# A change to a kernel

A Trainium2 kernel in raw Bass. Each change is traced through the code before it is run; then its result is given, and at the end why.

## The inputs

The reference program's inputs, by name, type and shape:

~~~text
x: float32 [100000, 128]
src: int32 [50000]
dst: int32 [50000]
edge_attr_16: float32 [50000, 16]
edge_weight: float32 [50000]
L0_gnn_Ws: float32 [3, 128, 128]
L0_gnn_bs: float32 [3, 128]
L0_gnn_gammas: float32 [3, 128]
L0_gnn_betas: float32 [3, 128]
L1_gnn_wpool1: float32 [128, 128]
L1_gnn_bpool1: float32 [128]
L1_gnn_wself1: float32 [128, 128]
L1_gnn_weve1: float32 [128, 128]
L1_gnn_wconv1: float32 [2]
L1_gnn_bconv1: float32 [1]
L1_gnn_bias1: float32 [128]
L1_gnn_wpool2: float32 [128, 128]
L1_gnn_bpool2: float32 [128]
L1_gnn_wself2: float32 [128, 128]
L1_gnn_weve2: float32 [128, 128]
L1_gnn_wconv2: float32 [2]
L1_gnn_bconv2: float32 [1]
L1_gnn_bias2: float32 [128]
L2_gnn_W1_l: float32 [128, 128]
L2_gnn_W1_r: float32 [128, 128]
L2_gnn_b1: float32 [128]
L2_gnn_W2_l: float32 [128, 128]
L2_gnn_W2_r: float32 [128, 128]
L2_gnn_b2: float32 [128]
L3_gnn_Wl: float32 [128, 128]
L3_gnn_bl: float32 [128]
L3_gnn_Wr: float32 [128, 128]
L3_gnn_br: float32 [128]
L3_gnn_We: float32 [16, 128]
L3_gnn_att: float32 [4, 32]
L3_gnn_bias: float32 [128]
L3_gnn_gamma: float32 [128]
L3_gnn_beta: float32 [128]
~~~

## The kernel

This version passes the check below. Parts that the changes do not touch are left out, as marked.

~~~python
from contextlib import ExitStack
import concourse.bass as bass
from concourse import mybir
F32 = mybir.dt.float32
I32 = mybir.dt.int32
U8 = mybir.dt.uint8
ALU = mybir.AluOpType
ACT = mybir.ActivationFunctionType
AX = mybir.AxisListType
P = 128
D = 128
T = 8
H = 4
CH = P * T
HALF = CH // 2
BN_EPS = 1e-5
LN_EPS = 1e-5
BIG = 3.0e38
FAR = 1 << 20
class Shapes:
    def __init__(self, n_nodes, n_edges):
        self.n, self.e = n_nodes, n_edges
        self.node_chunks = -(-n_nodes // CH)
        self.edge_chunks = -(-n_edges // CH)
        self.edge_tiles = self.edge_chunks * T
        self.edges_padded = self.edge_chunks * CH
        self.node_pairs, self.edge_pairs = self.node_chunks // 2, self.edge_chunks // 2
        assert self.node_chunks % 2 == 0 and self.edge_chunks % 2 == 1 and self.edge_pairs > 2
        self.last_nodes = n_nodes - (self.node_chunks - 1) * CH
        assert self.last_nodes % T == 0 and n_nodes < FAR
        self.last_rows = self.last_nodes // T
    def rows(self, c):
# ... lines 33 to 42 stand in the diff
        step(c, c % 2, c // 2)
def node_rows(t, c, sh):
    if isinstance(c, int):
        part = t[c * CH:c * CH + sh.rows(c) * T, :]
    else:
        part = t[bass.ds(c * CH, CH), :]
    return part.rearrange("(p j) f -> p j f", j=T)
class Phase:
    def __init__(self, nc, name):
        self.nc, self.name, self.stack, self.sems = nc, name, ExitStack(), []
    def __enter__(self):
        self.stack.__enter__()
        return self
    def __exit__(self, *a):
        self.nc.clear_and_free_semaphores(self.sems)
        self.nc.all_engine_barrier()
        return self.stack.__exit__(*a)
    def sb(self, name, shape, dt=F32):
# ... lines 61 to 88 left out
def load_constants(nc, a, k):
# ... lines 90 to 100 left out
    rows = {"gcn_b0": a["L0_gnn_bs"][0], "gcn_b1": a["L0_gnn_bs"][1], "gcn_b2": a["L0_gnn_bs"][2],
# ... lines 102 to 105 left out
    with Phase(nc, "const") as ph:
# ... lines 107 to 123 left out
        loads += [(k[n][:, :], w.partition_broadcast(P)) for n, w in rows.items()]
# ... lines 125 to 194 left out
def index_tables(nc, a, k, dram, sh):
    groups = -(-sh.edge_tiles // P)
    tail = sh.edge_tiles - (groups - 1) * P
    with Phase(nc, "index") as ph:
# ... lines 199 to 212 left out
        with nc.Block() as block:
# ... lines 214 to 262 left out
            def _(pe):
                pe.wait_ge(calc, 6)
                for i, (n, _) in enumerate(order):
                    for g in range(groups):
                        rows = P if g < groups - 1 else tail
                        mm = pe.transpose(bank[i][:, g * P:g * P + rows], flts[n][0:rows, g, :], k["ident"][0:rows, 0:rows])
                    mm.then_inc(in_psum, 1)
def degrees(nc, a, k, dram, sh):
# ... lines 271 to 273 left out
    real = sh.e - (sh.edge_chunks - 1) * CH
    in_slot = [(sh.edge_chunks + 1) // 2, sh.edge_chunks // 2]
    with Phase(nc, "deg") as ph:
# ... lines 277 to 309 left out
        with nc.Block() as block:
            @block.sync
            def _(sp):
                sp.wait_ge(constants_set, 3)
                def step(c, b, q):
                    if used_before(c, 2):
                        sp.wait_ge(masked, c - 1)
                    at = c * CH
                    sp.dma_start(dst_all[b][:, :], dram["dst_padded"][bass.ds(at, CH + 1)].partition_broadcast(P)).then_inc(dst_in[b], 16)
                    if used_before(c, 2):
                        sp.wait_ge(summed, c - 1)
                    n = real if isinstance(c, int) and c == sh.edge_chunks - 1 else CH
                    sp.dma_start(pairs[b][0:1, 0:n], a["edge_weight"][bass.ds(at, n)].partition_broadcast(1)).then_inc(ew_in[b], 16)
                sweep(sp, sh.edge_chunks, sh.edge_chunks - 1, step)
# ... lines 324 to 338 left out
            def _(act):
                act.wait_ge(constants_set, 3)
                with act.Fori(0, sh.node_chunks) as c:
# ... lines 342 to 345 left out
            def _(pe):
                def step(c, b, q):
                    pe.wait_ge(summed, c + 1)
                    pe.sem_inc(gate, 1)
                    if used_before(c, 2):
                        pe.wait_ge(counts_ready, c - 1)
                        pe.sem_inc(gate, 1)
                    for t in range(T):
                        mm = pe.transpose(sums_bank[b][:, t, :], sums[b][:, t * P:(t + 1) * P], k["ident"][0:2, 0:2])
                    mm.then_inc(turned, 1)
                sweep(pe, sh.edge_chunks, sh.edge_chunks - 1, step)
                pe.wait_ge(weighted, sh.edge_chunks)
# ... lines 358 to 362 left out
            def _(dve):
# ... lines 364 to 366 left out
                def step(c, b, q):
                    dve.wait_ge(dst_in[b], 16 * q + 16)
                    dve.tensor_tensor(k["same_run"][:, bass.ds(c * CH, CH)], dst_all[b][:, 1:CH + 1], dst_all[b][:, 0:CH],
                                      ALU.is_equal).then_inc(masked, 1)
                    dve.wait_ge(masked, c + 1)
                    dve.wait_ge(ew_in[b], 16 * q + 16)
                    if used_before(c, 1):
                        dve.wait_ge(summed, c)
                    if used_before(c, 2):
                        dve.wait_ge(turned, c - 1)
                    start = sums[1 - b][:, CH - 1:CH] if used_before(c, 1) else 0.0
                    dve.tensor_tensor_scan(sums[b][:, :], k["same_run"][0:2, bass.ds(c * CH, CH)], pairs[b][:, :],
                                           start, ALU.mult, ALU.add).then_inc(summed, 1)
                    if used_before(c, 2):
                        dve.wait_ge(scattered[b], 16 * T * q)
                    dve.wait_ge(turned, c + 1)
                    dve.tensor_copy(deg_slot[b][:, :], sums_bank[b][:, :, 0]).then_inc(deg_ready, 1)
                    dve.tensor_copy(k["inv_count"][:, bass.ds(c * T, T)], sums_bank[b][:, :, 1]).then_inc(counts_ready, 1)
                sweep(dve, sh.edge_chunks, sh.edge_chunks - 1, step)
                dve.wait_ge(counts_ready, sh.edge_chunks)
# ... lines 387 to 403 left out
                sweep(dve, sh.edge_chunks, sh.edge_chunks - 1, weigh)
# ... lines 405 to 410 left out
            def _(pool):
                nodes_end = pool.to_reg(sh.n - 1)
                def scatter(c, b, q):
                    if used_before(c, 2):
                        pool.wait_ge(scattered[b], 16 * T * q)
                        pool.sem_inc(gate, 1)
                    pool.tensor_copy(place_slot[b][:, :], k["place_idx"][:, bass.ds(c * T, T)]).then_inc(place_set, 1)
                    pool.wait_ge(deg_ready, c + 1)
                    pool.sem_inc(gate, 1)
                    pool.wait_ge(place_set, c + 1)
                    pool.sem_inc(gate, 1)
# ... lines 422 to 425 left out
                sweep(pool, sh.edge_chunks, sh.edge_chunks - 1, scatter)
                pool.wait_ge(dinv_out, 16)
                def gather(c, b, q):
                    if used_before(c, 2):
                        pool.wait_ge(weighted, c - 1)
                        pool.sem_inc(gate, 1)
                    pool.tensor_copy(src_slot[b][:, :], k["src_idx"][:, bass.ds(c * T, T)]).then_inc(src_set, 1)
                    pool.wait_ge(src_set, c + 1)
                    pool.sem_inc(gate, 1)
# ... lines 435 to 437 left out
                sweep(pool, sh.edge_chunks, sh.edge_chunks - 1, gather)
class EdgePhase(Phase):
    def __init__(self, nc, name, k, dram, sh, table, both_ends=False):
        super().__init__(nc, name)
        self.k, self.dram, self.sh, self.table = k, dram, sh, table
        self.ends = [("src", "src_idx")] + ([("dst", "dst_idx")] if both_ends else [])
    def __enter__(self):
        super().__enter__()
        self.rows = {n: [self.sb(f"rows_{n}{b}", [P, T, D]) for b in range(2)] for n, _ in self.ends}
# ... lines 447 to 457 left out
    def pool_program(self, pool):
        sh, k, n_ends = self.sh, self.k, len(self.ends)
        nodes_end = pool.to_reg(sh.n - 1)
        def gather(c, b, q):
            if used_before(c, 2):
                pool.wait_ge(self.turned, 2 * c - 2)
                pool.sem_inc(self.gate, 1)
# ... lines 465 to 467 left out
            pool.sem_inc(self.gate, 1)
            for t in range(T):
                for n, _ in self.ends:
                    pool.indirect_dma_start(self.rows[n][b][:, t, :], None, self.table[:, :],
                                            bass.IndirectOffsetOnAxis(self.idx[n][b][:, t:t + 1], 0)).then_inc(self.gathered[b], 16)
        def scatter(c, b):
            pool.wait_ge(self.result_ready, 2 * c + 2)
            pool.sem_inc(self.gate, 1)
            pool.tensor_copy(self.place[b][:, :], k["place_idx"][:, bass.ds(c * T, T)]).then_inc(self.place_set, 1)
            pool.wait_ge(self.place_set, c + 1)
            pool.sem_inc(self.gate, 1)
# ... lines 479 to 482 left out
        def step(c, b, q):
            gather(c, b, q)
            if used_before(c, 2):
                scatter(c - 2, b)
        sweep(pool, sh.edge_chunks, sh.edge_chunks - 1, step)
        for c in (sh.edge_chunks - 2, sh.edge_chunks - 1):
            scatter(c, c % 2)
        pool.wait_ge(self.scattered[0], 16 * T * ((sh.edge_chunks + 1) // 2))
        pool.wait_ge(self.scattered[1], 16 * T * (sh.edge_chunks // 2))
    def rows_landed(self, eng, b, q):
        n = 16 * T * len(self.ends)
        eng.wait_ge(self.gathered[b], n * q + n)
    def result_free(self, eng, c, b, q):
        if used_before(c, 2):
            eng.wait_ge(self.scattered[b], 16 * T * q)
def half_no(c, h):
    return 2 * c + (h + 1)
def tiles_of(h):
    return range(H * h, H * h + H)
def gat_edges(nc, a, k, dram, sh, name, table):
# ... lines 503 to 508 stand in the diff
        dT = [ph.sb(f"dT{h}", [P, HALF]) for h in range(2)]
        eT = [ph.sb(f"eT{h}", [n_attr, HALF]) for h in range(2)]
        val = [ph.sb(f"val{h}", [P, HALF]) for h in range(2)]
        pre = [ph.sb(f"pre{h}", [P, HALF]) for h in range(2)]
        top = [ph.sb(f"top{h}", [P, HALF + 1]) for h in range(2)]
        begin = [ph.sb(f"begin{h}", [P, HALF]) for h in range(2)]
        fall = [ph.sb(f"fall{h}", [P, HALF]) for h in range(2)]
        prob = [ph.sb(f"prob{h}", [P, HALF]) for h in range(2)]
        num = [ph.sb(f"num{h}", [P, HALF]) for h in range(2)]
        den = [ph.sb(f"den{h}", [P, HALF]) for h in range(2)]
        inv_den = [ph.sb(f"inv_den{h}", [P, H, heads]) for h in range(2)]
        src_ps = ph.ps("src", [P, HALF])
        dst_ps = ph.ps("dst", [P, HALF])
        attr_ps = ph.ps("attr", [P, HALF])
        val_ps = ph.ps("val", [P, HALF])
        pre_ps = ph.ps("pre", [P, HALF])
        logit_ps = ph.ps("logit", [P, HALF])
# ... lines 526 to 541 left out
        probs_v = ph.sem("probs_v")
        num_done = ph.sem("num_done")
# ... lines 544 to 547 left out
        with nc.Block() as block:
            @block.gpsimd
            def _(pool):
                pool.memset(attr[(sh.edge_chunks - 1) % 2][:, :, :], 0.0).then_inc(attr_set, 1)
                ph.pool_program(pool)
            @block.sync
            def _(sp):
                sp.wait_ge(attr_set, 1)
                def step(c, b, q):
                    if used_before(c, 2):
                        sp.wait_ge(ph.turned, 2 * c - 2)
                    ea = a["edge_attr_16"]
                    if isinstance(c, int) and c == sh.edge_chunks - 1:
                        whole, left = real // P, real % P
                        sp.dma_start(attr[b][:, 0:whole, :], ea[c * CH:c * CH + whole * P, :].rearrange("(t p) d -> p t d", p=P)).then_inc(attr_in[b], 16)
                        sp.dma_start(attr[b][0:left, whole, :], ea[c * CH + whole * P:sh.e, :]).then_inc(attr_in[b], 16)
                    else:
                        sp.dma_start(attr[b][:, :, :], ea[bass.ds(c * CH, CH), :].rearrange("(t p) d -> p t d", p=P)).then_inc(attr_in[b], 16)
                sweep(sp, sh.edge_chunks, sh.edge_chunks - 1, step)
            @block.tensor
            def _(pe):
                def front(c, b, q, h):
                    if h == 0:
                        ph.rows_landed(pe, b, q)
                        last = isinstance(c, int) and c == sh.edge_chunks - 1
                        pe.wait_ge(attr_in[b], 16 * q + 16 + (16 if last else 0))
                    if used_before(c, 1) or h:
                        pe.wait_ge(in_sb, 3 * (2 * c + h))
                    for i, t in enumerate(tiles_of(h)):
                        pe.transpose(src_ps[:, i * P:(i + 1) * P], ph.rows["src"][b][:, t, :], k["ident"][:, :])
                        pe.transpose(dst_ps[:, i * P:(i + 1) * P], ph.rows["dst"][b][:, t, :], k["ident"][:, :])
                        mm = pe.transpose(attr_ps[0:n_attr, i * P:(i + 1) * P], attr[b][:, t, :], k["ident"][:, :])
                    mm.then_inc(ph.turned, 1)
                    pe.wait_ge(in_sb, 3 * (2 * c + h) + 3)
                    if used_before(c, 1) or h:
                        pe.wait_ge(val_set, 2 * c + h)
                    pe.matmul(val_ps[:, :], k["gat_l"][:, :], sT[h][:, :], start=True, stop=True).then_inc(val_mm, 1)
                    if used_before(c, 1) or h:
                        pe.wait_ge(pre_set, 2 * c + h)
                    pe.matmul(pre_ps[:, :], k["gat_l"][:, :], sT[h][:, :], start=True, stop=False)
                    pe.matmul(pre_ps[:, :], k["gat_r"][:, :], dT[h][:, :], start=False, stop=False)
                    pe.matmul(pre_ps[:, :], k["gat_e"][0:n_attr, :], eT[h][:, :], start=False, stop=True).then_inc(pre_mm, 1)
                def logit(c, b, q, h):
                    pe.wait_ge(leaky, 2 * c + h + 1)
                    if used_before(c, 1) or h:
                        pe.wait_ge(lowered, 2 * c + h)
                    pe.matmul(logit_ps[:, :], k["head_att"][:, :], pre[h][:, :], start=True, stop=True).then_inc(logits, 1)
                def back(c, b, q, h):
                    pe.wait_ge(den_done, 2 * c + h + 1)
                    pe.wait_ge(num_done, 2 * c + h + 1)
                    if used_before(c, 1) or h:
                        pe.wait_ge(ph.result_ready, 2 * c + h)
                    for i in range(H):
                        pe.transpose(den_ps[:, i * P:(i + 1) * P], den[h][:, i * P:(i + 1) * P], k["ident"][:, :])
# ... lines 602 to 614 stand in the diff
                    for h in range(2):
                        act.wait_ge(ph.turned, 2 * c + h + 1)
                        if used_before(c, 1):
                            act.wait_ge(pre_mm, 2 * c + h - 1)
                        act.activation(sT[h][:, :], src_ps[:, :], ACT.Copy).then_inc(in_sb, 1)
                        act.activation(dT[h][:, :], dst_ps[:, :], ACT.Copy).then_inc(in_sb, 1)
                        act.activation(eT[h][:, :], attr_ps[0:n_attr, :], ACT.Copy).then_inc(in_sb, 1)
                        act.wait_ge(val_mm, 2 * c + h + 1)
                        if used_before(c, 1):
                            act.wait_ge(probs_v, 2 * c + h - 1)
                        act.activation(val[h][:, :], val_ps[:, :], ACT.Identity, bias=k["bl"][:, 0:1]).then_inc(val_set, 1)
                        act.wait_ge(pre_mm, 2 * c + h + 1)
                        if used_before(c, 1):
                            act.wait_ge(logits, 2 * c + h - 1)
                        act.activation(pre[h][:, :], pre_ps[:, :], ACT.Identity, bias=k["blr"][:, 0:1]).then_inc(pre_set, 1)
                        if used_before(c, 1):
                            act.wait_ge(diffs, 2 * c + h - 1)
                            act.sem_inc(ph.gate, 1)
                        act.activation(begin[h][:, :], k["same_run"][:, bass.ds(c * CH + h * HALF, HALF)], ACT.Copy,
                                       bias=-BIG, scale=BIG).then_inc(begun, 1)
                    for h in range(2):
                        act.wait_ge(lowered, 2 * c + h + 1)
                        act.activation(fall[h][:, :], fall[h][:, :], ACT.Exp).then_inc(exps, 1)
                        act.activation(prob[h][:, :], prob[h][:, :], ACT.Exp).then_inc(exps, 1)
                sweep(act, sh.edge_chunks, sh.edge_chunks - 1, step)
            @block.vector
            def _(dve):
                dve.memset(top[1][:, HALF:HALF + 1], 0.0).then_inc(top_set, 1)
                dve.wait_ge(top_set, 1)
                def leak(c, b, q, h):
                    dve.wait_ge(pre_set, 2 * c + h + 1)
                    dve.scalar_tensor_tensor(out=pre[h][:, :], in0=pre[h][:, :], scalar=0.2, in1=pre[h][:, :], op0=ALU.mult,
                                             op1=ALU.max).then_inc(leaky, 1)
                def front(c, b, q, h):
                    if used_before(c, 1):
                        dve.wait_ge(diffs, 2 * c + h - 1)
                        dve.wait_ge(exps, 2 * (2 * c + h - 1))
                    if used_before(c, 1) or h:
                        dve.wait_ge(topped, 2 * c + h)
                    dve.tensor_copy(top[h][:, 0:1], top[1 - h][:, HALF:HALF + 1]).then_inc(top_set, 1)
                    dve.wait_ge(top_set, 2 * c + h + 2)
                    dve.wait_ge(logits, 2 * c + h + 1)
                    dve.wait_ge(begun, 2 * c + h + 1)
                    dve.tensor_tensor_scan(top[h][:, 1:HALF + 1], begin[h][:, :], logit_ps[:, :], top[h][:, 0:1], ALU.add,
                                           ALU.max).then_inc(topped, 1)
                    if used_before(c, 1):
                        dve.wait_ge(num_done, 2 * c + h - 1)
                        dve.wait_ge(den_done, 2 * c + h - 1)
                    dve.wait_ge(topped, 2 * c + h + 1)
                    dve.tensor_tensor(fall[h][:, :], top[h][:, 0:HALF], begin[h][:, :], ALU.add).then_inc(diffs, 1)
                    dve.wait_ge(diffs, 2 * c + h + 1)
                    dve.tensor_tensor(prob[h][:, :], logit_ps[:, :], top[h][:, 1:HALF + 1], ALU.subtract)
                    dve.tensor_tensor(fall[h][:, :], fall[h][:, :], top[h][:, 1:HALF + 1], ALU.subtract).then_inc(lowered, 1)
                def back(c, b, q, h):
                    dve.wait_ge(exps, 2 * (2 * c + h + 1))
                    go_on = (lambda z: z[1 - h][:, HALF - 1:HALF] if h or used_before(c, 1) else 0.0)
                    if used_before(c, 1) or h:
                        dve.wait_ge(den_done, 2 * c + h)
                        dve.wait_ge(num_done, 2 * c + h)
                    if used_before(c, 1):
                        dve.wait_ge(multiplied, 2 * c + h - 1)
                    dve.tensor_tensor_scan(den[h][:, :], fall[h][:, :], prob[h][:, :], go_on(den), ALU.mult,
                                           ALU.add).then_inc(den_done, 1)
                    dve.tensor_tensor(val[h][:, :], val[h][:, :], prob[h][:, :], ALU.mult).then_inc(probs_v, 1)
                    dve.wait_ge(probs_v, 2 * c + h + 1)
                    dve.tensor_tensor_scan(num[h][:, :], fall[h][:, :], val[h][:, :], go_on(num), ALU.mult,
                                           ALU.add).then_inc(num_done, 1)
                def divide(c, b, q, h):
                    dve.wait_ge(multiplied, 2 * c + h + 1)
                    dens = den_ps[:, :].rearrange("p (t a w) -> p t a w", t=H, w=width)[:, :, :, 0]
                    dve.tensor_scalar(inv_den[h][:, :, :], dens, 1e-16, None, ALU.add).then_inc(guarded, 1)
                    dve.wait_ge(guarded, 2 * (2 * c + h) + 1)
                    dve.reciprocal(inv_den[h][:, :, :], inv_den[h][:, :, :]).then_inc(guarded, 1)
                    dve.wait_ge(guarded, 2 * (2 * c + h) + 2)
                    ph.result_free(dve, c, b, q)
                    dve.tensor_tensor(ph.result[b][:, H * h:H * h + H, :].rearrange("p t (a w) -> p (t a) w", w=width),
                                      out_ps[:, :].rearrange("p (t w) -> p t w", w=width),
# ... lines 692 to 706 stand in the diff
        self.stats = ph.sb(f"{name}_stats", [P, slots, 6])
        self.tmp = ph.sb(f"{name}_tmp", [P, 3, slots])
        self.root = ph.sb(f"{name}_root", [P, slots])
        self.scale = [ph.sb(f"{name}_scale{i}", [P, slots]) for i in range(copies)]
        self.shift = [ph.sb(f"{name}_shift{i}", [P, slots]) for i in range(copies)]
        self.step = ph.sem(f"{name}_step")
        self.steps = 5 + (RSQRT_STEPS + 1 if newton else 1)
        self.var_ready = ph.sem(f"{name}_var")
        self.rooted = ph.sem(f"{name}_rooted")
        self.ready = ph.sem(f"{name}_ready")
    def take(self, dve, z, n, slot):
        for j in range(T):
            ins = dve.bn_stats(self.stats[0:n, slot + j, :], z[0:n, j, :])
        return ins
    def solve(self, dve, turn, copy=0):
        self.solve_var(dve, turn, copy)
        self.solve_scale(dve, turn, copy)
# ... lines 724 to 753 left out
    def apply(self, act, out, z, n, slot, copy=0):
        for j in range(T):
            at = slot + j
            ins = act.activation(out[0:n, j, :], z[0:n, j, :], ACT.Identity, bias=self.shift[copy][0:n, at:at + 1],
                                 scale=self.scale[copy][0:n, at:at + 1])
        return ins
class NodePhase(Phase):
    def __init__(self, nc, name, sh, streams, out):
        super().__init__(nc, name)
        self.sh, self.streams, self.out_dram = sh, streams, out
# ... lines 764 to 770 left out
    def load_program(self, sp, free):
        def step(c, b, q):
            n = self.sh.rows(c)
            for name, src in self.streams.items():
                if used_before(c, 2):
                    for sem, per in free[name]:
                        sp.wait_ge(sem, per * (c - 1))
                sp.dma_start(self.buf[name][b][0:n, :, :], node_rows(src, c, self.sh)).then_inc(self.landed[name][b], 16)
        self.node_sweep(sp, step)
    def node_sweep(self, eng, step):
        sweep(eng, self.sh.node_chunks, self.sh.node_chunks - 1, step)
    def pair_sweep(self, eng, unit):
        unit(0, True)
        with eng.Fori(1, self.sh.node_pairs - 1) as q:
# ... lines 785 to 788 left out
    def store(self, eng, out, c, b):
        n = self.sh.rows(c)
        eng.wait_ge(self.out_ready, c + 1)
        eng.dma_start(node_rows(self.out_dram, c, self.sh), out[b][0:n, :, 0:D]).then_inc(self.stored[b], 16)
    def out_free(self, eng, c, b, q):
        if used_before(c, 2):
# ... lines 795 to 798 left out
def norm_nodes(nc, k, dram, sh, name, table, x0, out, scale_row, shift_row):
    with NodePhase(nc, name, sh, {"y": table, "x0": x0}, out) as ph:
        z = [ph.sb(f"z{b}", [P, T, D]) for b in range(2)]
        o = [ph.sb(f"o{b}", [P, T, D]) for b in range(2)]
        ln = Norm(ph, "ln", 2 * T)
        shifted, scaled, z_done = ph.sem("shifted"), ph.sem("scaled"), ph.sem("z_done")
        with nc.Block() as block:
            @block.sync
            def _(sp):
                ph.load_program(sp, {"y": [(scaled, 1)], "x0": [(z_done, 1)]})
            @block.gpsimd
            def _(pool):
                def step(c, b, q):
                    n = sh.rows(c)
                    x = ph.buf["x0"][b][0:n, :, :]
                    ph.have(pool, "x0", b, q)
                    pool.tensor_tensor(x, x, spread_slots(shift_row[0:n, :], [n, T, D]), ALU.add).then_inc(shifted, 1)
                ph.node_sweep(pool, step)
            @block.vector
            def _(dve):
                def unit(q, first):
                    for b in range(2):
                        c, n = 2 * q + b, sh.rows(2 * q + b)
# ... lines 822 to 828 left out
                        dve.tensor_tensor(z[b][0:n, :, :], z[b][0:n, :, :], ph.buf["x0"][b][0:n, :, :], ALU.add).then_inc(z_done, 1)
                    for b in range(2):
                        dve.wait_ge(z_done, 2 * q + b + 1)
                        ins = ln.take(dve, z[b], sh.rows(2 * q + b), b * T)
                    ins.then_inc(ln.step, 1)
                    ln.solve(dve, q)
                ph.pair_sweep(dve, unit)
            @block.scalar
            def _(act):
                def unit(q, first):
                    ln.take_root(act, q, k["ln_eps"])
                    act.wait_ge(ln.ready, q + 1)
                    for b in range(2):
                        c, n = 2 * q + b, sh.rows(2 * q + b)
                        if not first:
                            act.wait_ge(ph.stored[b], 16 * q)
                        ln.apply(act, o[b], z[b], n, b * T).then_inc(ph.out_ready, 1)
# ... lines 846 to 849 left out
def gat_nodes(nc, k, dram, sh, name, table, out):
    pairs = sh.node_pairs
    with Phase(nc, name) as ph:
        sums, x, z1, z2 = ([ph.sb(f"{n}{i}", [P, T, D]) for i in range(4)] for n in ("sums", "x", "z1", "z2"))
        o = [ph.sb(f"o{b}", [P, T, D]) for b in range(2)]
        ln = Norm(ph, "ln", 4 * T, newton=True, copies=2)
# ... lines 856 to 860 left out
        def stages(eng, a, b, c):
# ... lines 862 to 867 left out
            with eng.Fori(2, pairs // 2) as q:
# ... lines 869 to 872 left out
        def chunks(m, par):
            for b in range(2):
                c = m * 2 + b
                yield c, 2 * par + b, sh.rows(c), not isinstance(m, int) or m >= 2
# ... lines 877 to 880 left out
        with nc.Block() as block:
            @block.sync
            def _(sp):
                def load(m, par):
                    for c, i, n, again in chunks(m, par):
# ... lines 886 to 892 left out
            def _(pool):
                def bias(m, par):
                    for c, i, n, again in chunks(m, par):
# ... lines 896 to 898 left out
                def gamma(m, par):
                    for c, i, n, again in chunks(m, par):
# ... lines 901 to 903 left out
                    for c, i, n, again in chunks(m, par):
# ... lines 905 to 909 left out
            def _(act):
                def gelu(m, par):
                    for c, i, n, again in chunks(m, par):
                        act.wait_ge(biased, c + 1)
                        act.activation(sums[i][0:n, :, :], sums[i][0:n, :, :], ACT.Gelu).then_inc(gelu_done, 1)
                def norm1(m, par):
                    act.wait_ge(ln.ready, m + 1)
                    for c, i, n, again in chunks(m, par):
                        if again:
                            act.wait_ge(out_ready, c - 3)
                        ln.apply(act, z2[i], z1[i], n, (i % 2) * T, copy=par).then_inc(normed, 1)
                def norm2(m, par):
                    act.wait_ge(ln.ready, m + 2)
                    for c, i, n, again in chunks(m, par):
                        if not isinstance(m, int) or m >= 1:
                            act.wait_ge(stored[i % 2], m * 16)
                        ln.apply(act, o[i % 2], z2[i], n, (2 + i % 2) * T, copy=1 - par).then_inc(out_ready, 1)
                    for c, i, n, again in chunks(m, par):
# ... lines 928 to 933 left out
            def _(dve):
                dve.memset(ln.stats[:, :, :], 1.0).then_inc(stats_set, 1)
                dve.wait_ge(stats_set, 1)
                def sum1(m, par):
                    for c, i, n, again in chunks(m, par):
# ... lines 939 to 943 left out
                    for c, i, n, again in chunks(m, par):
                        dve.wait_ge(z1_done, c + 1)
                        ins = ln.take(dve, z1[i], n, (i % 2) * T)
                    if isinstance(m, int) and m == 0:
                        ins.then_inc(ln.step, 1)
                        ln.solve(dve, 0, copy=0)
                def sum2(m, par):
                    for c, i, n, again in chunks(m, par):
# ... lines 952 to 954 left out
                    for c, i, n, again in chunks(m, par):
                        dve.wait_ge(z2_done, c + 1)
                        ins = ln.take(dve, z2[i], n, (2 + i % 2) * T)
                    ins.then_inc(ln.step, 1)
                    if not isinstance(m, int) or m >= 1:
                        dve.wait_ge(out_ready, 2 * m)
                    ln.solve(dve, m + 1, copy=1 - par)
                stages(dve, sum1, sum2, nothing)
def merged_sweep(eng, k, sh, edge_unit, node_unit):
    full, last = sh.edge_pairs, sh.node_pairs - 1
    def ready(j):
        at = slice(j + 1, j + 2) if isinstance(j, int) else bass.ds(j + 1, 1)
        return eng.value_load(k["ready"][0:1, at], min_val=0, max_val=last)
    def nodes(first, end, at, scattered):
        with eng.If(first < end):
            with eng.Fori(first, end) as m:
# ... lines 971 to 974 left out
    with eng.Fori(1, full) as j:
        before2, before, end = ready(j - 2), ready(j - 1), ready(j)
# ... lines 977 to 979 left out
    before2, before = ready(full - 2), ready(full - 1)
    edge_unit(full, before * 4 + 4 * full, before2 * 4 + 4 * (full - 1), 2)
    if node_unit:
        at = 4 * full + 2
        nodes(before, last, at, None)
        node_unit(last, last * 4 + at, None)
class Conv(Phase):
    def __init__(self, nc, name, k, dram, sh, table, out, streams):
        super().__init__(nc, name)
        self.k, self.dram, self.sh, self.table, self.out_dram, self.streams = k, dram, sh, table, out, streams
    def __enter__(self):
        super().__enter__()
        self.rows = [self.sb(f"rows{b}", [P, T, D]) for b in range(2)]
# ... lines 993 to 1005 left out
        self.out_read = self.sem("out_read")
# ... lines 1007 to 1014 left out
    def grant(self, eng, semaphores):
        for sem, n in semaphores:
            eng.sem_inc(sem, n)
    def pool_program(self, pool):
        sh, k = self.sh, self.k
        nodes_end = pool.to_reg(sh.n - 1)
        def gather(c, b, free_at):
            if free_at is not None:
                pool.wait_ge(self.turned, free_at)
                pool.sem_inc(self.gate, 1)
            pool.tensor_copy(self.idx[b][:, :], k["src_idx"][:, bass.ds(c * T, T)]).then_inc(self.slots, 1)
            pool.wait_ge(self.slots, c + 1)
            pool.sem_inc(self.gate, 1)
            for t in range(T):
                pool.indirect_dma_start(self.rows[b][:, t, :], None, self.table[:, :],
                                        bass.IndirectOffsetOnAxis(self.idx[b][:, t:t + 1], 0)).then_inc(self.gathered[b], 16)
        def scatter(c, b, ready_at):
            pool.wait_ge(self.out_read, ready_at)
            pool.sem_inc(self.gate, 1)
            pool.tensor_copy(self.place[b][:, :], k["place_idx"][:, bass.ds(c * T, T)]).then_inc(self.place_set, 1)
            pool.wait_ge(self.place_set, c + 1)
            pool.sem_inc(self.gate, 1)
# ... lines 1037 to 1051 left out
    def all_scattered(self, b):
        return 16 * T * ((self.sh.edge_chunks + 1 - b) // 2)
    def rows_landed(self, eng, j, b):
        eng.wait_ge(self.gathered[b], 16 * T * j + 16 * T)
    def turn_edges(self, pe, j, at, halves):
        for i in range(halves):
# ... lines 1058 to 1061 left out
            for n in range(H):
                mm = pe.transpose(self.turn_ps[i % 2][:, n * P:(n + 1) * P], self.rows[i // 2][:, H * (i % 2) + n, :],
                                  self.k["ident"][:, :])
            mm.then_inc(self.turned, 1)
    def multiply_edges(self, pe, at, halves, ready, lhs, weight):
        for i in range(halves):
            ready(i)
            if not isinstance(at, int) or at + i >= 2:
                pe.wait_ge(self.out_read, at + i - 1)
# ... lines 1071 to 1081 left out
    def load_nodes(self, sp, m, at, scattered_pairs):
        for name in sorted(self.streams, key=lambda name: name == "sums"):
            for b in range(2):
                c = m * 2 + b
                if name == "y":
                    sp.wait_ge(self.nodes_turned, 2 * m + b + 1)
                    sp.sem_inc(self.gate, 1)
                if name in self.used:
                    sp.wait_ge(self.used[name], 2 * m + b + 1)
                    sp.sem_inc(self.gate, 1)
                if name == "sums" and b == 0:
                    for s in range(2):
                        sp.wait_ge(self.scattered[s], self.all_scattered(s) if scattered_pairs is None else scattered_pairs * (16 * T))
                        sp.sem_inc(self.gate, 1)
                sp.dma_start(self.buf[name][b][0:self.sh.rows(c), :, :],
# ... lines 1097 to 1099 left out
    def turn_nodes(self, pe, m, at):
        for i in range(4):
            n = self.sh.rows(m * 2 + i // 2)
# ... lines 1103 to 1109 left out
    def multiply_nodes(self, pe, m, at, weight, between=None):
        for i in range(4):
            if i == 2 and between:
                between()
            n = self.sh.rows(m * 2 + i // 2)
            pe.wait_ge(self.turn_read, at + i + 1)
            pe.wait_ge(self.out_read, at + i - 1)
# ... lines 1117 to 1120 left out
    def turned_to_sbuf(self, act, m, at, scale_shift=None):
        for i in range(4):
            n = self.sh.rows(m * 2 + i // 2)
            act.wait_ge(self.turned, at + i + 1)
            if i % 2:
                act.sem_inc(self.nodes_turned, 1)
# ... lines 1127 to 1133 left out
    def store_before(self, act, m, out):
        act.wait_ge(self.finished, 2 * m + 2)
        act.sem_inc(self.gate, 1)
        if isinstance(m, int):
            self.store_pair(act, m - 1, out)
        else:
            with act.If(0 < m):
                self.store_pair(act, (m - 1).with_bounds(min_val=0), out)
            with act.Else():
                for b in range(2):
                    act.sem_inc(self.stored[b], 16)
    def store_pair(self, act, m, out):
        for b in range(2):
            c = m * 2 + b
            act.dma_start(node_rows(self.out_dram, c, self.sh), out[b][0:self.sh.rows(c), :, 0:D]).then_inc(self.stored[b], 16)
# ... lines 1149 to 1153 left out
class GcnEdges:
    def __init__(self, ph, weight, scale_shift):
        self.ph, self.weight, self.scale_shift = ph, weight, scale_shift
# ... lines 1157 to 1161 left out
    def sync(self, sp, j, at, at_before, halves):
        for b in range(halves // 2):
            if at_before is not None:
                sp.wait_ge(self.weighted, 4 * j + 2 * b - 2)
                sp.sem_inc(self.ph.gate, 1)
# ... lines 1167 to 1172 left out
        ph, ss = self.ph, self.scale_shift
# ... lines 1174 to 1183 left out
    def vector(self, dve, j, at, at_before, halves):
        ph = self.ph
# ... lines 1186 to 1197 left out
        for i in range(halves):
            dve.wait_ge(ph.multiplied, at + i + 1)
            ph.result_free(dve, j, i)
            dve.tensor_copy(ph.result_half(i), ph.out_half(i)).then_inc(ph.out_read, 1)
# ... lines 1202 to 1206 left out
class EveEdges:
    def __init__(self, ph, no):
        k = ph.k
        self.ph = ph
# ... lines 1211 to 1222 left out
        ph = self.ph
# ... lines 1224 to 1232 left out
    def scalar(self, act, j, at, at_before, halves):
        ph = self.ph
        later = at_before is not None
        def begin(i):
            if later or i >= 2:
                act.wait_ge(self.lo_done, 4 * j + i - 1)
            act.sem_inc(ph.gate, 1)
# ... lines 1240 to 1273 left out
    def vector(self, dve, j, at, at_before, halves):
        ph = self.ph
# ... lines 1276 to 1298 left out
        for i in range(halves):
            dve.wait_ge(ph.multiplied, at + i + 1)
            ph.result_free(dve, j, i)
            dve.tensor_tensor(ph.result_half(i), ph.out_half(i), spread_slots(self.const[:, :], [P, H, D]),
                              ALU.subtract).then_inc(ph.out_read, 1)
class SageEdges:
    def __init__(self, ph, weight):
        self.ph, self.weight = ph, weight
# ... lines 1307 to 1316 left out
        ph = self.ph
# ... lines 1318 to 1322 left out
    def vector(self, dve, j, at, at_before, halves):
        ph = self.ph
# ... lines 1325 to 1331 left out
        for i in range(halves):
# ... lines 1333 to 1335 left out
            dve.tensor_tensor(ph.result_half(i), ph.out_half(i), spread_features(counts, [P, H, D]), ALU.mult).then_inc(ph.out_read, 1)
class GcnNodes:
    def __init__(self, ph, no, scale_shift, next_scale_shift, as_rows):
        self.ph, self.no, self.scale_shift, self.next_ss, self.as_rows = ph, no, scale_shift, next_scale_shift, as_rows
# ... lines 1340 to 1361 left out
        ph = self.ph
        ph.turn_nodes(pe, m, at)
        ph.multiply_nodes(pe, m, at, self.weight, lambda: self.add_gram(pe, m, (P, P)))
    def add_gram(self, pe, m, rows):
        for b in range(2):
            pe.wait_ge(self.ph.finished, 2 * m + b + 1)
            for t in range(T):
                mm = pe.matmul(self.gram[:, 0:D + 1], self.y1[b][0:rows[b], t, 0:D], self.y1[b][0:rows[b], t, :], start=False,
                               stop=False, skip_group_check=True)
            mm.then_inc(self.gram_done, 1)
    def tensor_end(self, pe):
        last = self.ph.sh.node_chunks - 2
        self.add_gram(pe, self.ph.sh.node_pairs, (self.ph.sh.rows(last), self.ph.sh.rows(last + 1)))
# ... lines 1375 to 1380 left out
        ph = self.ph
        ph.turned_to_sbuf(act, m, at, self.scale_shift)
        self.finish_scalar(act, m)
    def finish_scalar(self, act, m):
        ph = self.ph
        for b in range(2):
            n = ph.sh.rows((m - 1) * 2 + b)
# ... lines 1388 to 1392 left out
    def finish_vector(self, dve, m):
        pass
    def vector(self, dve, m, at, scattered):
        ph, k = self.ph, self.ph.k
        for b in range(2):
            n = ph.sh.rows(m * 2 + b)
# ... lines 1399 to 1403 left out
        for b in range(2):
            n = ph.sh.rows(m * 2 + b)
# ... lines 1406 to 1408 left out
            for t in range(T):
                ins = dve.scalar_tensor_tensor(out=self.res_b[b][0:n, t, :], in0=ph.buf["sums"][b][0:n, t, :],
                                               scalar=self.scales[b][0:n, 0, t:t + 1], in1=self.res_b[b][0:n, t, :],
                                               op0=ALU.mult, op1=ALU.add)
            ins.then_inc(ph.used["sums"], 1)
        for i in range(4):
            b = i // 2
            n = ph.sh.rows(m * 2 + b)
# ... lines 1417 to 1420 left out
            for t in range(H):
                tt = H * (i % 2) + t
                ins = dve.scalar_tensor_tensor(out=self.acc[b][0:n, tt, :], in0=ph.out_ps[i % 2][0:n, t * D:(t + 1) * D],
                                               scalar=self.scales[b][0:n, 1, tt:tt + 1], in1=self.res_b[b][0:n, tt, :],
                                               op0=ALU.mult, op1=ALU.add)
            ins.then_inc(ph.out_read, 1)
            if i % 2:
                dve.wait_ge(ph.out_read, at + i + 1)
                dve.sem_inc(self.acc_done, 1)
# ... lines 1430 to 1433 left out
    def vector_end(self, dve):
        ph, k, sh = self.ph, self.ph.k, self.ph.sh
        gamma, beta = k[f"gamma{self.no}"], k[f"beta{self.no}"]
        mean, sq, var, m2, root = (self.small[:, i:i + 1] for i in range(5))
        ss, step, gram = self.next_ss, self.bn_step, self.gram
# ... lines 1439 to 1456 left out
        if self.last:
# ... lines 1458 to 1460 left out
            dve.sem_inc(step, 1)
# ... lines 1462 to 1465 left out
class LinearNodes:
    def __init__(self, ph, weight, bias, finish):
        self.ph, self.weight, self.bias, self.finish = ph, weight, bias, finish
        self.part, self.z, self.o = ([ph.sb(f"{n}{b}", [P, T, D]) for b in range(2)] for n in ("part", "z", "o"))
        self.part_done, self.z_done, self.gated = ph.sem("part_done"), ph.sem("z_done"), ph.sem("gated")
        if finish == "norm":
            self.ln = Norm(ph, "ln", 2 * T)
        self.grants = [(ph.nodes_turned, 2)] + [(ph.used[n], 2) for n in ph.used] + [(s, 16) for s in ph.stored]
    def tensor_start(self, pe):
        pass
    def tensor(self, pe, m, at, scattered):
        self.ph.turn_nodes(pe, m, at)
        self.ph.multiply_nodes(pe, m, at, self.weight)
    def tensor_end(self, pe):
        pass
    def vector_start(self, dve):
        for b in range(2):
            dve.memset(self.z[b][:, :, :], 0.0).then_inc(self.z_done, 1)
        if self.finish == "norm":
            dve.wait_ge(self.z_done, 2)
            dve.memset(self.ln.stats[:, :, :], 1.0).then_inc(self.ln.step, 1)
            self.ln.solve_var(dve, 0)
# ... lines 1488 to 1493 stand in the diff
            ph.have(dve, "sums", m, b)
            if norm:
                ph.have(dve, "x0", m, b)
                ins = dve.tensor_tensor(part, sums, ph.buf["x0"][b][0:n, :, :], ALU.add)
            else:
                ins = dve.tensor_tensor(part, sums, spread_slots(self.bias[0:n, :], [n, T, D]), ALU.add)
            ins.then_inc(ph.used["sums"], 1)
        if norm:
            for b in range(2):
                n = ph.sh.rows(m * 2 + b)
                part = self.part[b][0:n, :, :]
# ... lines 1505 to 1511 stand in the diff
            half = slice(H * (i % 2), H * (i % 2) + H)
            dve.wait_ge(ph.multiplied, at + i + 1)
            if i % 2 == 0:
                if norm:
                    dve.wait_ge(self.part_done, 2 * m + b + 1)
                else:
# ... lines 1518 to 1529 stand in the diff
            self.ln.solve_var(dve, m + 1)
    def finish_vector(self, dve, m):
        if self.finish == "norm":
            self.ln.solve_scale(dve, m)
        if self.finish == "swish":
            for b in range(2):
                n = self.ph.sh.rows((m - 1) * 2 + b)
                dve.wait_ge(self.gated, 2 * m + b + 1)
                dve.tensor_tensor(self.o[b][0:n, :, :], self.o[b][0:n, :, :], self.z[b][0:n, :, :], ALU.mult).then_inc(self.ph.finished, 1)
    def vector_end(self, dve):
        pass
    def scalar(self, act, m, at, scattered):
        self.ph.turned_to_sbuf(act, m, at)
        self.finish_scalar(act, m)
    def finish_scalar(self, act, m):
        ph = self.ph
        if self.finish == "norm":
            self.ln.take_root(act, m, ph.k["ln_eps"])
            act.wait_ge(self.ln.ready, m + 1)
        for b in range(2):
            n = ph.sh.rows((m - 1) * 2 + b)
            ph.out_free(act, m, b)
            if self.finish == "norm":
                self.ln.apply(act, self.o[b], self.z[b], n, b * T).then_inc(ph.finished, 1)
            else:
                f, done = (ACT.Relu, ph.finished) if self.finish == "relu" else (ACT.Sigmoid, self.gated)
                act.wait_ge(self.z_done, 2 * m + b + 1)
                act.activation(self.o[b][0:n, :, :], self.z[b][0:n, :, :], f).then_inc(done, 1)
        ph.store_before(act, m, self.o)
def run_conv(nc, ph, edges, nodes):
    k, sh = ph.k, ph.sh
    with nc.Block() as block:
# ... lines 1562 to 1579 left out
        def _(dve):
            nodes.vector_start(dve)
            merged_sweep(dve, k, sh, lambda *u: edges.vector(dve, *u), lambda *u: nodes.vector(dve, *u))
            nodes.finish_vector(dve, sh.node_pairs)
            nodes.vector_end(dve)
def gcn_conv(nc, k, dram, sh, name, no, table, x0, out, scale_shift, next_scale_shift, as_rows=None):
# ... lines 1586 to 1590 left out
def eve_conv(nc, k, dram, sh, name, no, table, out, finish, x0=None):
# ... lines 1592 to 1594 left out
def sage_conv(nc, k, dram, sh, name, no, table, out, finish, x0=None):
# ... lines 1596 to 1598 left out
def build(nc, a, out):
    sh = Shapes(a["x"].shape[0], a["src"].shape[0])
# ... lines 1601 to 1609 left out
    with ExitStack() as ctx:
# ... lines 1611 to 1643 left out
        eve_conv(nc, k, dram, sh, "m5", 2, rows_a, rows_c, "norm", x0=rows_b)
        sage_conv(nc, k, dram, sh, "m6", 1, rows_c, rows_a, "swish")
        sage_conv(nc, k, dram, sh, "m7", 2, rows_a, rows_b, "norm", x0=rows_c)
# ... lines 1647 to 1663 left out
~~~

## The check

Each version is built for the chip and then run in the instruction-level simulator with its race detector on. The run must end, and the outputs must be finite and agree with the reference within bounds. A version can fail by a data race, a semaphore race, a deadlock, NaN or inf, wrong values, a read of memory that it has not written, or a refusal by the build. The simulator fills memory that was never written with NaN and refuses most reads of bytes that still belong to an earlier tile.

## Change 1, to the kernel above

~~~diff
--- before.py
+++ after.py
@@ -33,10 +33,10 @@
         return self.last_rows if isinstance(c, int) and c == self.node_chunks - 1 else P
 def used_before(c, lag):
     return not isinstance(c, int) or c >= lag
-def sweep(eng, chunks, full, step):
-    step(0, 0, 0)
-    step(1, 1, 0)
-    with eng.Fori(1, full // 2) as q:
+def sweep(eng, chunks, full, step, peeled=1):
+    for c in range(2 * peeled):
+        step(c, c % 2, c // 2)
+    with eng.Fori(peeled, full // 2) as q:
         step(2 * q, 0, q)
         step(2 * q + 1, 1, q)
     for c in range(full // 2 * 2, chunks):
@@ -503,6 +503,9 @@
     n_attr = a["edge_attr_16"].shape[1]
     heads, width = a["L3_gnn_att"].shape
     real = sh.e - (sh.edge_chunks - 1) * CH
+    last_chunk = (sh.edge_chunks - 1, (sh.edge_chunks - 1) % 2, (sh.edge_chunks - 1) // 2)
+    def chunk_before(c, b, q):
+        return c - 1, 1 - b, q - (1 - b)
     with EdgePhase(nc, name, k, dram, sh, table, both_ends=True) as ph:
         attr = [ph.sb(f"attr{b}", [P, T, n_attr]) for b in range(2)]
         sT = [ph.sb(f"sT{h}", [P, HALF]) for h in range(2)]
@@ -602,13 +605,15 @@
                         mm = pe.transpose(out_ps[:, i * P:(i + 1) * P], num[h][:, i * P:(i + 1) * P], k["ident"][:, :])
                     mm.then_inc(multiplied, 1)
                 def step(c, b, q):
-                    front(c, b, q, 0)
-                    front(c, b, q, 1)
+                    for h in range(2):
+                        front(c, b, q, h)
+                        if used_before(c, 1):
+                            back(*chunk_before(c, b, q), h)
                     logit(c, b, q, 0)
                     logit(c, b, q, 1)
-                    back(c, b, q, 0)
-                    back(c, b, q, 1)
                 sweep(pe, sh.edge_chunks, sh.edge_chunks - 1, step)
+                for h in range(2):
+                    back(*last_chunk, h)
             @block.scalar
             def _(act):
                 def step(c, b, q):
@@ -692,15 +697,17 @@
                                       spread_features(inv_den[h][:, :, :].rearrange("p t a -> p (t a)"), [P, H * heads, width]),
                                       ALU.mult).then_inc(ph.result_ready, 1)
                 def step(c, b, q):
-                    leak(c, b, q, 0)
-                    leak(c, b, q, 1)
+                    for h in range(2):
+                        leak(c, b, q, h)
+                        if used_before(c, 1):
+                            divide(*chunk_before(c, b, q), h)
                     front(c, b, q, 0)
                     front(c, b, q, 1)
                     back(c, b, q, 0)
                     back(c, b, q, 1)
-                    divide(c, b, q, 0)
-                    divide(c, b, q, 1)
-                sweep(dve, sh.edge_chunks, sh.edge_chunks - 1, step)
+                sweep(dve, sh.edge_chunks, sh.edge_chunks - 1, step, peeled=2)
+                for h in range(2):
+                    divide(*last_chunk, h)
 class Norm:
     def __init__(self, ph, name, slots, newton=False, copies=1):
         self.slots, self.newton = slots, newton
@@ -1488,6 +1495,8 @@
     def vector(self, dve, m, at, scattered):
         ph = self.ph
         norm = self.finish == "norm"
+        if norm:
+            self.finish_vector(dve, m)
         for b in range(2):
             n = ph.sh.rows(m * 2 + b)
             part, sums = self.part[b][0:n, :, :], ph.buf["sums"][b][0:n, :, :]
@@ -1505,7 +1514,8 @@
                 dve.wait_ge(ph.used["sums"], 2 * m + b + 3)
                 dve.sem_inc(ph.used["x0"], 1)
                 dve.tensor_tensor(part, part, spread_slots(self.bias[0:n, :], [n, T, D]), ALU.add).then_inc(self.part_done, 1)
-        self.finish_vector(dve, m)
+        if not norm:
+            self.finish_vector(dve, m)
         for i in range(4):
             b = i // 2
             n = ph.sh.rows(m * 2 + b)
@@ -1518,12 +1528,12 @@
                     dve.wait_ge(ph.used["sums"], 2 * m + b + 3)
                 dve.wait_ge(ph.finished, 2 * m + b + 1)
             dve.tensor_tensor(self.z[b][0:n, half, :], ph.out_half(i, n), self.part[b][0:n, half, :], ALU.add).then_inc(ph.out_read, 1)
-        for b in range(2):
-            dve.wait_ge(ph.out_read, at + 2 * b + 2)
-            if norm:
-                ins = self.ln.take(dve, self.z[b], ph.sh.rows(m * 2 + b), b * T)
-            else:
-                dve.sem_inc(self.z_done, 1)
+            if i % 2:
+                dve.wait_ge(ph.out_read, at + i + 1)
+                if norm:
+                    ins = self.ln.take(dve, self.z[b], n, b * T)
+                else:
+                    dve.sem_inc(self.z_done, 1)
         if norm:
             ins.then_inc(self.ln.step, 1)
             dve.wait_ge(self.ln.ready, m + 1)
~~~

### Trace

1. Hunks in order.
- `sweep`: gains `peeled`; with the default 1 it emits steps 0 and 1 and `Fori(1, full // 2)` as before.
- `gat_edges` head: adds `last_chunk` and `chunk_before`.
- PE `step`: the order becomes front(c,0), back(c-1,0), front(c,1), back(c-1,1), logit(c,0), logit(c,1). The last back comes after the sweep. It touches src/dst/attr/val/pre/logit/den/out PSUM and `turned`, `val_mm`, `pre_mm`, `multiplied`.
- DVE `step`: leak(c,0), divide(c-1,0), leak(c,1), divide(c-1,1), fronts, backs; `peeled=2`. It touches `inv_den`, `result`, `guarded`, `result_ready`.
- `LinearNodes.vector`: for "norm", `finish_vector` moves ahead of the part sums.
- Same method: `ln.take` and the `z_done` increment move into the half loop at odd i.

2. Index arithmetic of `chunk_before`. For c = 2q, b = 0 it gives (2q-1, 1, q-1). For c = 2q+1, b = 1 it gives (2q, 0, q). The last chunk has b = 0, since edge_chunks is odd, so its predecessor is (c-1, 1, q-1). `last_chunk` holds (edge_chunks-1, 0, edge_pairs), which agrees. With `peeled=2`, DVE runs steps 0 to 3 as ints and loops from q = 2, a non-empty loop because `self.edge_pairs > 2`. In the first looped trip divide sees chunk 3, so treating a register c as `used_before(c, 2)` is true in fact. PE loops from q = 1, where back sees chunk 1, and its only lag is 1. The indices hold.

3. Is there a deadlock in the new PE/DVE order? Take c = 1.
- PE front(1,0) needs `in_sb` 6, `val_set` 2 and `pre_set` 2, all from ACT's first loop of step 0.
- PE back(0,0) waits `den_done` 1 and `num_done` 1, from DVE back(0,0) in DVE step 0.
- DVE leak(1,0) waits `pre_set` 3, which ACT gives after front(1,0), and divide(0,0) waits `multiplied` 1.
- PE front(1,1) waits `val_set` 3 and `pre_set` 3. ACT reaches them after `probs_v` 1, `logits` 1 and `diffs` 1, all DVE or PE step 0.
- PE back(0,1) waits `result_ready` 1, from divide(0,0), which stands after leak(1,0) and does not need front(1,1).
- logit(1,0) waits `leaky` 3. No cycle appears.

A middle trip c has the same shape. On Pool, scatter(c-2) waits `result_ready` 2c-2, given by divide(c-2,1) in DVE step c-1. divide(c-1) waits `scattered[b]` for chunk c-3, issued in Pool step c-1. At the end, divide(last) waits the scatter of last-2, issued in Pool's last step. The order closes.

4. Are den_ps and out_ps safe? back(c-1,1) waits `result_ready` 2c-1, the increment on divide(c-1,0)'s final read of out_ps; the den_ps read came earlier, behind `guarded`. The buffers `den[h]` and `num[h]` are rewritten by DVE back(c,h) after `dve.wait_ge(multiplied, 2 * c + h - 1)`, which is PE back(c-1,h)'s last transpose. That line closes it.

5. Which waits did front(c) formerly inherit from back(c-1) on PE? They are `den_done` and `num_done` up to 2c, and `result_ready` 2c-1. Before the change, every front(c,0) matmul was issued after PE had waited for num_done 2c, so any ACT work behind `val_mm` 2c+1 was ordered after both num scans of chunk c-1. Now front(c,0) precedes back(c-1,0), so that inheritance is gone. ACT's own waits must stand alone.

6. ACT buffers, one at a time. `sT`, `dT` and `eT` are guarded by `pre_mm` 2c+h-1, the last matmul that reads them. `pre[h]` is guarded by `logits` 2c+h-1, the matmul that reads it after the leak. `begin[h]` is guarded by `diffs` 2c+h-1; the top scan that also reads it finished before, by `topped`. `fall` and `prob` are rewritten first by DVE, which waits `num_done` and `den_done` 2c+h-1.

7. `val[h]`: who reads it last? DVE back does
`dve.tensor_tensor(val[h]..., val[h]..., prob[h]..., ALU.mult).then_inc(probs_v, 1)`, then
`dve.tensor_tensor_scan(num[h]..., fall[h]..., val[h]..., ...).then_inc(num_done, 1)`.
The scan is the last reader, and its completion raises `num_done`. ACT rewrites with
`act.wait_ge(val_mm, 2 * c + h + 1)`, `act.wait_ge(probs_v, 2 * c + h - 1)`, then `act.activation(val[h]...)`.
`probs_v` marks the product, one instruction before the scan.

With c = 1, h = 0: ACT waits `val_mm` 3 and `probs_v` 1. PE front(1,0) gives val_mm 3 after rows_landed, `attr_in`, `in_sb` 6 to 9 and `val_set` 2. Its predecessor on PE is logit(0,1), which waits `leaky` 2 and `lowered` 1. None of these follows the num scan of (0,0). On DVE, product(0,0) raises probs_v to 1 and only then does the scan read `val[0]`. ACT, released by that same increment, may write chunk 1's values into `val[0]` during the scan.

8. Does another path order the two? ACT's preceding instructions are the Exps of (0,1), which wait `lowered` 2, raised in DVE front(0,1) before back(0,0). `turned` 3 comes from front(1,0), already covered. The gather of chunk 1 has no wait on num; for a middle chunk c Pool waits `turned` 2c-2 and `result_ready` 2c-2, the latter from divide(c-2,1). Neither reaches chunk c-1's scans. Nothing orders it.

For h = 1, front(1,1) stands after back(0,0), which waits num_done 1 only. ACT's `val[1]` write waits `probs_v` 2, while num scan (0,1) raises num_done 2. That pair is open as well. As the Trainium skill's architecture page says, engines run in parallel unless a semaphore stands between them, and unsynchronised access to one memory is a hazard.

9. Remaining hunks. `solve_scale` first: ACT's `take_root(m)` follows `turned_to_sbuf`, and the node loads put y and x0 ahead of sums, so nothing printed makes ACT wait for the part sums of this step. The bodies of `solve_scale` and `turn_nodes` are left out. `ln.take` at odd i waits `out_read` at+i+1, covering both halves of z[b]; `ins` still ends as b = 1's last bn_stats before `ln.step`. No fault is seen there.

10. Weighing. The pipelining keeps indices, PSUM and progress intact, but removes the PE order that stood between num scan (c-1,h) and ACT's rewrite of `val[h]`. The wait on `probs_v` ends one instruction too early, already at chunk 1, and recurs on every later chunk. ACT is likely to be released by exactly that increment, so a real overlap is plausible and the missing order is certain. The forecast is a data race on `val`, reported ahead of any wrong values.

Verdict before the run: it fails with a data race (chance of passing: 4 in 100).

### Result

The version failed with a data race.

~~~text
RaceCondition: Single-core race (core 0)
WRITE(e8_val0) without proper synchronization with prior op READ(e8_val0) which is DVE instruction #12820, but this WRITE is only synchronized with DVE instructions through #12819.
Prior Instruction I-15533 : DVE TensorScalarPtr wait:S[e8_probs_v]>=1 out=[dt.float32@e8_num0_set:[[512, 128], [1, 512]]] in=[dt.float32@e8_fall0_set:[[512, 128], [1, 512]], 0, dt.float32@e8_val0_set:[[512, 128], [1, 512]]] op0=AluOpType.mult reverse0=False op1=AluOpType.add reverse1=False apply_transpose=False is_tensor_scalar_addr=False is_scalar_tensor_tensor=True is_tensor_tensor_scan=True negate_second_output=False  update:S[e8_num_done]++1
Current Instruction I-15332 : ACT Activation wait:S[e8_probs_v]>=1 out=[dt.float32@e8_val0_set:[[512, 128], [1, 512]]] in=[dt.float32@e8_val_set:[[512, 128], [1, 512]], dt.float32@k_bl_set:[[1, 128], [1, 1]], 1, 0] func=ActivationFunctionType.Identity  update:S[e8_val_set]++1
~~~

## Trying a fix

Step 7 found this: ACT's write of `e8_val0`, released by `e8_probs_v` >= 1, is ordered through DVE #12819, while the scan reading it is #12820. The wait can name that scan's own increment, `num_done`, at the same count; this covers both halves.

~~~diff
--- before.py
+++ after.py
@@ -627,5 +627,5 @@
                         act.wait_ge(val_mm, 2 * c + h + 1)
                         if used_before(c, 1):
-                            act.wait_ge(probs_v, 2 * c + h - 1)
+                            act.wait_ge(num_done, 2 * c + h - 1)
                         act.activation(val[h][:, :], val_ps[:, :], ACT.Identity, bias=k["bl"][:, 0:1]).then_inc(val_set, 1)
                         act.wait_ge(pre_mm, 2 * c + h + 1)
~~~

`num_done` reaches 2c+h-1 when the num scan of (c-1, h) completes, so ACT's write follows the last read of `val[h]`. That scan needs only chunk c-1's Exps and PE's back(c-2, h), all earlier in their programs, so no new cycle arises. DVE alone raises the semaphore, in order. The remaining risk is a second fault in the moved node code, whose `solve_scale` and `turn_nodes` bodies are left out; it looks small. Chance of passing: 90 in 100.

The patched version passed the check.

The patched version passed, so the simulator finds no further race or deadlock; it was not run on a chip. The patch cures the fault and keeps every hunk; no hunk was tested alone. The forecast's "needs only" is false: DVE's `divide(c-2, 1)` comes before that scan, with `dve.wait_ge(multiplied, 2 * c + h + 1)` and `ph.result_free(dve, c, b, q)`, so `back(c-2, 1)` and Pool's scatters count too.

## Why change 1 failed

The rule comes from the code and the message: a writer on another engine must be ordered after the last reader, by its own wait or through a chain of waits. The short wait also stands in the passing kernel. There PE ran `back(c-1, 1)`, with its wait `num_done` >= 2c, before `front(c, 0)`, so `val_mm` 2c + 1 implied that both scans had ended. On a chip the engines likewise run in parallel, so chunk 0's scan could read chunk 1 values (not run).

The trace in hindsight. Step 7 decided it, and it holds: it named the last reader of `val[h]` and the very pair reported. Step 5, which holds too, had already found which inherited wait vanished. One detail of step 3 is false: ACT raises `val_set` 3 and `pre_set` 3 before it waits for `diffs` 1, which stands ahead of `in_sb` 12, also awaited by front(1,1); the step's conclusion does not change. The open h = 1 pair of step 8 is not in the message; the same changed line covers it. The pass of the patched version also settles, for the simulator, the progress check of step 3 and the `LinearNodes` reordering. Step 9 rested partly on left-out bodies, `solve_scale` among them. Step 10's view that ACT is likely released by that increment is a timing estimate no run measures.

To carry over. When a software-pipelining change moves one engine's block later, list the waits its successors inherited from it, and check that each buffer's rewriter is still ordered after the last reader, by its own wait or through waits that remain. A wait on an earlier step's increment does not give that order by itself.
